# A change to a kernel

A Trainium2 kernel in raw Bass. Each change is traced through the code before it is run; then its result is given, and at the end why.

## The inputs

The reference program's inputs, by name, type and shape:

~~~text
L0_attn_x: float32 [4, 512, 128]
L0_attn_Wq: float32 [128, 128]
L0_attn_bq: float32 [128]
L0_attn_Wk: float32 [128, 128]
L0_attn_bk: float32 [128]
L0_attn_Wv: float32 [128, 128]
L0_attn_bv: float32 [128]
L0_ffn_W_enc: float32 [128, 256]
L0_ffn_b_enc: float32 [256]
L0_ffn_W_s2c: float32 [256, 64]
L0_ffn_b_s2c: float32 [64]
L0_ffn_Wr: float32 [64, 8]
L0_ffn_br: float32 [8]
L0_ffn_W1: float32 [8, 64, 128]
L0_ffn_b1: float32 [8, 128]
L0_ffn_W2: float32 [8, 128, 64]
L0_ffn_b2: float32 [8, 64]
L0_ffn_W_c2s: float32 [64, 256]
L0_ffn_b_c2s: float32 [256]
L0_ffn_W_dec: float32 [256, 128]
L0_ffn_b_dec: float32 [128]
L0_ffn_ln_g: float32 [128]
L0_ffn_ln_b: float32 [128]
~~~

## The kernel

This version passes the check below. Parts that the changes do not touch are left out, as marked.

~~~python
from contextlib import ExitStack
import concourse.bass as bass
from concourse import mybir
ALU = mybir.AluOpType
ACT = mybir.ActivationFunctionType
AX_X = mybir.AxisListType.X
F32 = mybir.dt.float32
BF16 = mybir.dt.bfloat16
# ... lines 9 to 15 stand in the diff
    W_enc, b_enc, W_s2c, b_s2c, Wr, br, W1, b1, W2, b2,
    W_c2s, b_c2s, W_dec, b_dec, ln_g, ln_b,
    out,
):
    B, S, D = x.shape
    H = W_enc.shape[1]
    M = W_s2c.shape[1]
    E = Wr.shape[1]
    EH = W1.shape[2]
    T = S // P
    TH = T // 2
    SH = S // 2
    HC = H // P
    assert D == P and EH == P and M == 64 and E == 8 and T * D == 512 and HC == 2
    SCALE = float(D) ** -0.5
# ... lines 31 to 33 left out
    x_dram = x.rearrange("b (p t) d -> b p t d", t=T)
    out_dram = out.rearrange("b (p t) d -> b p t d", t=T)
    gates_dram = [nc.dram_tensor(f"gates{b}", [E, S], F32) for b in range(B)]
    with ExitStack() as ctx:
        def sb(name, shape, dt=F32):
            return ctx.enter_context(nc.sbuf_tensor(name, shape, dt))
        def psum(name, shape):
            return ctx.enter_context(nc.psum_tensor(name, shape, F32))
        def sem(name):
            return ctx.enter_context(nc.semaphore(name))
        ident = sb("ident", [P, P])
        ones = sb("ones", [P, P])
        ones_bf = sb("ones_bf", [P, P], BF16)
        expert_no = sb("expert_no", [P, E])
        minus_half = sb("minus_half", [P, T])
# ... lines 49 to 55 stand in the diff
        wv_stats = sb("wv_stats", [P, 6])
        wv_mean = sb("wv_mean", [P, 2])
# ... lines 58 to 64 left out
        w_s2c = sb("w_s2c", [P, HC, M])
        b_cont = sb("b_cont", [P, 1])
# ... lines 67 to 86 left out
        x_in = sb("x_in", [P, B, T, D])
        x_mid = sb("x_mid", [P, B, T, D])
        x_out = sb("x_out", [P, B, T, D])
        xn = sb("xn", [P, 2, T, D])
        xnT = sb("xnT", [P, 2, S])
        yT = sb("yT", [P, 2, S])
# ... lines 93 to 102 left out
        cont = sb("cont", [P, 2, SH])
# ... lines 104 to 123 left out
        zn = sb("zn", [P, 2, T, D])
        LN_X, LN_ATT, LN_MID, LN_DEC, LN_Z = range(5)
        HALVES = [(0, TH), (TH, T)]
        def parts(n, b):
            if n in (LN_ATT, LN_MID):
                return HALVES
            if n == LN_X:
                return HALVES if b < 2 else [(0, T)]
            return HALVES if b == B - 1 else [(0, T)]
        def parts_done(n, b, i):
            return sum(len(parts(n, k)) for k in range(b)) + i + 1
        stats = sb("stats", [P, 5, 2, T, 6])
        mean_var = sb("mean_var", [P, 5, 2, T, 2])
# ... lines 137 to 142 stand in the diff
        ps_t = psum("ps_t", [P, S])
# ... lines 144 to 149 stand in the diff
            return (ps_c if b == 0 else ps_o)[:, c]
        def logit_banks(b):
            return ps_c if b == 0 else ps_o
        def hidden_banks(b, e):
            banks = ps_s if e // 2 % 2 == 0 else ps_o if b == B - 1 else ps_c
            return banks[:, :, e % 2 * SH:(e % 2 + 1) * SH]
        def gates_bank(b):
            return ps_a if b == B - 1 else ps_c[:, 1]
        def token_halves(ap):
            return ap.rearrange("p (h s) -> p h s", h=2)
        def decoded(b, t):
# ... lines 161 to 167 stand in the diff
        d_enc = sem("d_enc")
        d_s2c = sem("d_s2c")
# ... lines 170 to 181 left out
        g_ones = sem("g_ones")
        g_s2c = sem("g_s2c")
# ... lines 184 to 189 stand in the diff
        pe_bias = sem("pe_bias")
        pe_bcont = sem("pe_bcont")
        pe_bdec = sem("pe_bdec")
        pe_b2 = sem("pe_b2")
        pe_xnT = sem("pe_xnT")
        pe_y = sem("pe_y")
# ... lines 196 to 209 left out
        a_xnT = sem("a_xnT")
        a_wqk = sem("a_wqk")
        a_wa = sem("a_wa")
        a_y = sem("a_y")
        a_v = sem("a_v")
        a_exp = sem("a_exp")
        a_pT = sem("a_pT")
# ... lines 217 to 219 left out
        a_cont = sem("a_cont")
        a_e2 = sem("a_e2")
        a_gT = sem("a_gT")
# ... lines 223 to 228 stand in the diff
        v_bias = sem("v_bias")
        v_bias2 = sem("v_bias2")
# ... lines 231 to 237 left out
        v_xn = sem("v_xn")
# ... lines 239 to 245 left out
        v_diff = sem("v_diff")
        v_gate = sem("v_gate")
# ... lines 248 to 267 stand in the diff
                sp.dma_start(w_r[half * M:(half + 1) * M], Wr).then_inc(d_router, 16)
            sp.dma_start(br_all[:, :], br.partition_broadcast(P)).then_inc(d_router, 16)
            sp.dma_start(w2[:, :, :], W2.rearrange("e h m -> h e m")).then_inc(d_w2, 16)
            sp.dma_start(b2_rows[:, :], b2).then_inc(d_w2, 16)
            sp.dma_start(w_dec_raw[:, :, :], W_dec.rearrange("(c p) d -> p c d", p=P)).then_inc(d_dec, 16)
# ... lines 273 to 287 stand in the diff
                sp.dma_start(gates_dram[b].ap(), gateT[0:E, b % 2]).then_inc(d_gate_out, 16)
                sp.wait_ge(d_gate_out, 16 * (b + 1))
                if b >= 2:
                    sp.wait_ge(v_gated, E * (b - 1))
                for j in range(4):
                    two = slice(2 * j, 2 * j + 2)
                    sp.dma_start(gate_all[:, b % 2, two],
# ... lines 295 to 303 left out
        def _(pool):
# ... lines 305 to 311 left out
            nc.gpsimd.affine_select(out=centre[:, :], in_=centre[:, :], compare_op=ALU.not_equal, fill=1.0 - 1.0 / P,
                                    base=0, pattern=[[-1, P]], channel_multiplier=1).then_inc(g_centre, 1)
            nc.gpsimd.memset(inv_row[:, :], 1.0 / P).then_inc(g_centre, 1)
            nc.gpsimd.memset(ones[:, :], 1.0).then_inc(g_ones, 1)
            def inverse_std(n, b, i):
                t0, t1 = parts(n, b)[i]
# ... lines 318 to 323 stand in the diff
            nc.gpsimd.memset(ones_bf[:, :], 1.0).then_inc(g_ones, 1)
            for h in range(2):
                inverse_std(LN_X, 1, h)
            pool.wait_ge(d_s2c, 16)
            nc.gpsimd.tensor_scalar(w_s2c[:, :, :], w_s2c_raw[:, :, :], 0.5, None, ALU.mult).then_inc(g_s2c, 1)
# ... lines 329 to 331 left out
            for e in range(E):
                nc.gpsimd.memset(expert_no[:, e:e + 1], float(e)).then_inc(g_const, 1)
            nc.gpsimd.memset(gateT[:, :, :], 0.0).then_inc(g_zero_rows, 1)
            for h in range(2):
                inverse_std(LN_ATT, 0, h)
                inverse_std(LN_MID, 0, h)
            inverse_std(LN_X, 2, 0)
            for h in range(2):
# ... lines 340 to 377 stand in the diff
                                     ACT.Identity).then_inc(a_v, 1)
            def exps(b, t):
                act.wait_ge(v_max, T * b + t + 1)
                nc.scalar.activation(probs[:, b % 2, t], ps_s[:, t % 2], ACT.Exp, bias=neg_max[:, b % 2, t:t + 1],
                                     accum_out=prob_sum[:, b % 2, t:t + 1]).then_inc(a_exp, 1)
            def pT_out(b, t):
                act.wait_ge(pe_pT, T * b + t + 1)
                nc.scalar.activation(probsT[:, b % 2, t], ps_t[:, :].rearrange("p (k q) -> p k q", k=T),
                                     ACT.Identity).then_inc(a_pT, 1)
# ... lines 387 to 391 left out
            def hT_out(b):
                act.wait_ge(pe_hT, b + 1)
                nc.scalar.activation(hT[:, b % 2], ps_a[:, :], ACT.Identity).then_inc(a_hT, 1)
            def spike(b, c):
                act.wait_ge(pe_enc, HC * b + c + 1)
                nc.scalar.activation(spikes[:, b % 2, c], enc_bank(b, c), ACT.Tanh,
                                     bias=bias_half[:, c:c + 1], scale=0.5).then_inc(a_enc, 1)
            def cont_out(b):
# ... lines 400 to 406 stand in the diff
            def gate_out(b):
                act.wait_ge(pe_gT, b + 1)
                if b == 0:
                    act.wait_ge(g_zero_rows, 4)
                if b >= 2:
                    act.wait_ge(d_gate_out, 16 * (b - 1))
                nc.scalar.activation(gateT[0:E, b % 2], gates_bank(b)[0:E], ACT.Identity).then_inc(a_gT, 1)
            def moe_out(b):
                act.wait_ge(pe_moe, b + 1)
                nc.scalar.activation(moeT[:, b % 2], ps_t[:, 0:SH], ACT.Identity).then_inc(a_moe, 1)
            def spike2(b, c):
                act.wait_ge(pe_c2s, b + 1)
                nc.scalar.activation(spikes2[:, b % 2, c].rearrange("p (h s) -> p h s", h=2),
                                     ps_c[:, :, c * SH:(c + 1) * SH], ACT.Tanh,
                                     bias=bias_half[:, HC + c:HC + c + 1], scale=0.5).then_inc(a_c2s, 1)
            def spike2_last(h, c):
                b = B - 1
                act.wait_ge(pe_c2s, b + 1)
                nc.scalar.activation(spikes2[:, b % 2, c, h * SH:(h + 1) * SH], ps_c[:, h, c * SH:(c + 1) * SH],
                                     ACT.Tanh, bias=bias_half[:, HC + c:HC + c + 1], scale=0.5).then_inc(a_c2s, 1)
            def dec_square(b, i):
                if b == B - 1:
                    act.wait_ge(pe_dec, parts_done(LN_DEC, b, i))
                else:
                    act.wait_ge(v_z1, parts_done(LN_DEC, b, i))
# ... lines 432 to 441 stand in the diff
            xnT_out(0)
            y_out(0)
# ... lines 444 to 476 left out
            for b in range(2):
# ... lines 478 to 485 left out
                if b >= 1:
# ... lines 487 to 498 stand in the diff
                if more:
# ... lines 500 to 502 left out
                    values_out(m + 1)
# ... lines 504 to 522 stand in the diff
            dec_square(2, 0)
            moe_out(3)
            for h in range(2):
                for c in range(HC):
# ... lines 527 to 579 stand in the diff
                    pe.wait_ge(a_exp, T * b + t - 1)
                nc.tensor.matmul(ps_s[:, t % 2], yT[:, b % 2, t * P:(t + 1) * P], xnT[:, b % 2],
                                 start=True, stop=True).then_inc(pe_s, 1)
            def turn_probs(b, t):
# ... lines 584 to 589 stand in the diff
                    mm = nc.tensor.transpose(ps_t[:, k * P:(k + 1) * P], probs[:, b % 2, t, k * P:(k + 1) * P],
                                             ident[:, :])
                mm.then_inc(pe_pT, 1)
            def attend(b, t):
                pe.wait_ge(a_pT, T * b + t + 1)
                if t == 0:
                    pe.wait_ge(a_v, b + 1)
                if b >= 1 and t % TH == 0:
                    pe.wait_ge(v_mid, T * (b - 1) + t + TH)
                if b == B - 1 and t == 0:
                    pe.wait_ge(v_logit, B - 2)
                for k in range(T):
                    mm = nc.tensor.matmul(attn_out(t), probsT[:, b % 2, t, k], v[:, b % 2, k],
# ... lines 603 to 605 left out
            def turn_h(b):
# ... lines 607 to 611 left out
                for t in range(T):
                    mm = nc.tensor.transpose(ps_a[:, t * P:(t + 1) * P], hn[:, b % 2, t], ident[:, :])
                mm.then_inc(pe_hT, 1)
            def encode(b, c):
                pe.wait_ge(a_hT, b + 1)
                if c == 0:
# ... lines 618 to 621 left out
                    elif b < B - 1:
# ... lines 623 to 625 left out
                nc.tensor.matmul(enc_bank(b, c), w_enc[:, c * P:(c + 1) * P], hT[:, b % 2],
# ... lines 627 to 637 stand in the diff
            def route(b):
                pe.wait_ge(a_cont, b + 1)
                if b == 0:
                    pe.wait_ge(d_router, 48)
                for u in range(TH):
                    for h in range(2):
                        half = slice(h * M, (h + 1) * M)
                        mm = nc.tensor.matmul(logit_banks(b)[:, h, u * E:(u + 1) * E],
                                              cont[half, b % 2, u * P:(u + 1) * P], w_r[half, :], start=True, stop=True)
                mm.then_inc(pe_logit, 1)
            def turn_gates(b):
                pe.wait_ge(v_gate, 9 * (b + 1))
                for t in range(T):
                    mm = nc.tensor.transpose(gates_bank(b)[0:E, t * P:(t + 1) * P], gate[:, b % 2, t], ident[:, :])
                mm.then_inc(pe_gT, 1)
            def hidden_pair(b, p):
                if p == 0:
                    if b == 0:
                        pe.wait_ge(d_w1, 32)
                    elif b >= 2:
                        pe.wait_ge(v_gated, E * (b - 1) + 6)
                if p == 1:
                    if b == B - 1:
                        pe.wait_ge(v_logit, B)
                    else:
                        pe.wait_ge(a_gT, b + 1)
                        if b >= 1:
                            pe.wait_ge(v_z1, b)
                            pe.wait_ge(a_dec_square, T * b)
                if p >= 2:
                    pe.wait_ge(v_gated, E * b + 2 * (p - 1))
                for e in range(2 * p, 2 * p + 2):
                    for h in range(2):
                        half = slice(h * M, (h + 1) * M)
                        mm = nc.tensor.matmul(hidden_banks(b, e)[:, h], w1[half, e], cont[half, b % 2],
                                              start=True, stop=True)
                mm.then_inc(pe_h, 1)
# ... lines 675 to 686 left out
            def expert_out(b, e):
                pe.wait_ge(v_gated, E * b + e + 1)
                for h in range(2):
                    mm = nc.tensor.matmul(ps_t[h * M:(h + 1) * M, 0:SH], w2[:, e], gated[:, e, h * SH:(h + 1) * SH],
# ... lines 691 to 693 left out
            def to_spikes(b):
# ... lines 695 to 700 left out
                for c in range(HC):
                    for h in range(2):
                        half = slice(h * M, (h + 1) * M)
                        mm = nc.tensor.matmul(ps_c[:, h, c * SH:(c + 1) * SH], w_c2s[half, c * P:(c + 1) * P],
                                              moeT[half, b % 2], start=True, stop=True)
                mm.then_inc(pe_c2s, 1)
            def decode(b, t):
                if b == 0 and t == 0:
                    pe.wait_ge(v_bdec, 7)
                if b < B - 1 and t == 0:
                    pe.wait_ge(a_c2s, HC * (b + 1))
                nc.tensor.matmul(decoded(b, t), ones_bf[:, :], b_dec_stack[:, :], start=True, stop=False)
                for c in range(HC):
                    mm = nc.tensor.matmul(decoded(b, t), spikes2[:, b % 2, c, t * P:(t + 1) * P], w_dec[:, c],
                                          start=False, stop=(c == HC - 1))
# ... lines 716 to 723 stand in the diff
            scores(0, 0)
            scores(0, 1)
            project_v(0)
            pe.wait_ge(d_rows, 16 * 5)
            nc.tensor.transpose(ps_c[:, 0, 0:ROWS], bias_rows[:, :], ident[0:ROWS, 0:ROWS]).then_inc(pe_bias, 1)
# ... lines 729 to 738 left out
            for h in range(2):
                for c in range(HC):
                    mm = nc.tensor.matmul(ps_c[h * M:(h + 1) * M, 1, 0:1], w_s2c[:, c], ones[:, 0:1],
# ... lines 742 to 764 left out
            for e in range(E):
                mm = nc.tensor.matmul(ps_c[0:E, 1, 0:M], b1_diag[:, e], w2[:, e], start=(e == 0), stop=(e == E - 1))
            mm.then_inc(pe_b2, 1)
# ... lines 768 to 773 left out
            turn_x(2)
# ... lines 775 to 783 stand in the diff
                turn_probs(m, 0)
                scores(m, 2)
                if b >= 1:
                    decode(b - 1, 0)
# ... lines 788 to 793 stand in the diff
                    decode(b - 1, 3)
                attend(m, 1)
# ... lines 796 to 802 stand in the diff
                    project_y(m + 1)
                attend(m, 3)
                hidden_pair(b, 0)
                hidden_pair(b, 1)
                if more:
                    project_v(m + 1)
# ... lines 809 to 825 left out
                to_cont(n)
# ... lines 827 to 838 stand in the diff
            expert_biases(2)
# ... lines 840 to 849 stand in the diff
            expert_out(2, 6)
            expert_out(2, 7)
# ... lines 852 to 865 stand in the diff
            for h in range(2):
                pe.wait_ge(a_c2s, HC * (B - 1) + HC * (h + 1))
                for t in range(*HALVES[h]):
                    decode(B - 1, t)
        @block.vector
        def _(dve):
            def statistics(n, b, i, source):
                t0, t1 = parts(n, b)[i]
# ... lines 874 to 876 left out
                for t in range(t0, t1):
                    dve.wait_ge(v_stats[n], T * b + t + 1)
                    nc.vector.bn_aggr(mean_var[:, n, b % 2, t], stats[:, n, b % 2, t]).then_inc(v_mv[n], 1)
                dve.wait_ge(v_mv[n], T * b + t1)
                nc.vector.tensor_scalar(var_eps[:, n, b % 2, part], mean_var[:, n, b % 2, part, 1], EPS, None,
                                        ALU.add).then_inc(v_veps[n], 1)
            def normed(n, b, i, source, result, done):
                t0, t1 = parts(n, b)[i]
                dve.wait_ge(g_rstd[n], parts_done(n, b, i))
                for t in range(t0, t1):
                    nc.vector.tensor_scalar(result(t), source(t), mean_var[:, n, b % 2, t, 0:1], inv(n, b, t),
                                            ALU.subtract, ALU.mult).then_inc(done, 1)
# ... lines 889 to 896 stand in the diff
                    normed(LN_X, b, i, lambda t: x_in[:, b, t], lambda t: xn[:, b % 2, t], v_xn)
            def row_max(b, t):
                dve.wait_ge(pe_s, T * b + t + 1)
                nc.vector.tensor_reduce(neg_max[:, b % 2, t:t + 1], ps_s[:, t % 2], AX_X, ALU.max,
                                        negate=True).then_inc(v_max, 1)
            def attn_var(b, h):
                dve.wait_ge(a_exp, T * b + TH * (h + 1))
# ... lines 904 to 920 left out
            def router_top(b):
                i = b % 2
                dve.wait_ge(pe_logit, b + 1)
                if b == 0:
                    dve.wait_ge(d_router, 48)
                nc.vector.tensor_tensor(logits[:, i].rearrange("p (r u) e -> p r u e", r=2),
                                        logit_banks(b)[:, :, 0:2 * E].rearrange("p r (u e) -> p r u e", u=2),
                                        br_all[:, :].unsqueeze(1).unsqueeze(1).to_broadcast([P, 2, 2, E]),
                                        ALU.add).then_inc(v_logit, 1)
                dve.wait_ge(v_logit, b + 1)
                for t in range(T):
                    nc.vector.max(top[:, i, t], logits[:, i, t]).then_inc(v_top, 1)
                dve.wait_ge(v_top, T * (b + 1))
                nc.vector.tensor_tensor(top_diff[:, i], top[:, i, :, 1], top[:, i, :, 0],
                                        ALU.subtract).then_inc(v_diff, 1)
                for t in range(T):
                    nc.vector.max_index(top_no[:, i, t], top[:, i, t], logits[:, i, t]).then_inc(v_topno, 1)
# ... lines 938 to 960 left out
            def gate_hidden(b, e):
                dve.wait_ge(pe_h, E // 2 * b + e // 2 + 1)
                dve.wait_ge(d_gate_in[b % 2][e // 2], 16 * (b // 2 + 1))
                if e == 0 and b >= 1:
                    dve.wait_ge(pe_moe, b)
                nc.vector.scalar_tensor_tensor(token_halves(gated[:, e]), hidden_banks(b, e), b1_minus[:, e:e + 1],
                                               token_halves(gate_all[:, b % 2, e]),
                                               ALU.max, ALU.mult).then_inc(v_gated, 1)
            def dec_scale(b, i):
                t0, t1 = parts(LN_DEC, b)[i]
                if b == B - 1:
                    dve.wait_ge(a_dec_square, T * b + t1)
                else:
                    dve.wait_ge(pe_dec, parts_done(LN_DEC, b, i))
                if b == 0:
                    dve.wait_ge(d_ln, 32)
                bank = (ps_a if b == B - 1 and i else ps_t)[:, :] if b == B - 1 else ps_c[:, 0]
                nc.vector.tensor_tensor(z1[:, b % 2, t0:t1], bank[:, t0 * P:t1 * P].rearrange("p (t d) -> p t d", d=D),
                                        g_all[:, :].unsqueeze(1).to_broadcast([P, t1 - t0, D]),
                                        ALU.mult).then_inc(v_z1, 1)
            def dec_var(b, i):
                t0, t1 = parts(LN_DEC, b)[i]
                dve.wait_ge(a_dec_square, T * b + t1)
                nc.vector.tensor_scalar(var_eps[:, LN_DEC, b % 2, t0:t1], dec_square_sum[:, b % 2, t0:t1], 1.0 / D, EPS,
                                        ALU.mult, ALU.add).then_inc(v_veps[LN_DEC], 1)
            def z_stats(b, i):
                dve.wait_ge(g_rstd[LN_DEC], parts_done(LN_DEC, b, i))
                dve.wait_ge(v_z1, parts_done(LN_DEC, b, i))
                t0, t1 = parts(LN_Z, b)[i]
                for t in range(t0, t1):
                    nc.vector.scalar_tensor_tensor(z[:, b % 2, t], z1[:, b % 2, t], inv(LN_DEC, b, t), b_all[:, :],
# ... lines 992 to 1013 stand in the diff
            x_norm(1)
            dve.wait_ge(pe_bias, 1)
            nc.vector.tensor_copy(bias_cols[:, :], ps_c[:, 0, 0:ROWS]).then_inc(v_bias, 1)
            dve.wait_ge(v_bias, 1)
            nc.vector.tensor_scalar(bias_half[:, 0:HC], bias_cols[:, R_ENC:R_ENC + HC], 0.5, None,
                                    ALU.mult).then_inc(v_bias2, 1)
            nc.vector.tensor_scalar(bias_half[:, HC:2 * HC], bias_cols[:, R_C2S:R_C2S + HC], 0.5, None,
                                    ALU.mult).then_inc(v_bias2, 1)
# ... lines 1022 to 1045 left out
            nc.vector.tensor_scalar(b1_minus[:, :], bias_cols[:, R_B1:R_B1 + E], -1.0, None, ALU.mult).then_inc(v_b1, 1)
# ... lines 1047 to 1049 left out
            row_max(1, 2)
            mid_norm(0, 0)
            mid_stats(0, 1)
            row_max(1, 3)
# ... lines 1054 to 1065 stand in the diff
            dve.wait_ge(v_bdec, 2)
            nc.vector.tensor_tensor(b_dec_rest[:, :], b_dec_sum[:, :], b_dec_hi[:, :], ALU.subtract).then_inc(v_bdec, 1)
# ... lines 1068 to 1072 left out
            nc.vector.tensor_tensor(b_dec_stack[64:65], b_dec_rest[64:65], b_dec_mid[64:65], ALU.subtract).then_inc(
                v_bdec, 1)
            attn_var(1, 1)
# ... lines 1076 to 1086 stand in the diff
                if b >= 1:
                    router_top(b)
                row_max(m, 2)
                if b >= 1:
                    router_gates(b)
                row_max(m, 3)
                if b >= 1:
                    dec_scale(b - 1, 0)
                attn_var(m, 0)
                if b >= 1:
                    dec_var(b - 1, 0)
                mid_stats(m, 0)
# ... lines 1099 to 1104 stand in the diff
                mid_stats(m, 1)
                gate_hidden(b, 2)
                gate_hidden(b, 3)
# ... lines 1108 to 1156 stand in the diff
        "L0_ffn_ln_g", "L0_ffn_ln_b"]
def kernel(**inputs):
# ... lines 1159 to 1173 left out
~~~

## The check

Each version is built for the chip and then run in the instruction-level simulator with its race detector on. The run must end, and the outputs must be finite and agree with the reference within bounds. A version can fail by a data race, a semaphore race, a deadlock, NaN or inf, wrong values, a read of memory that it has not written, or a refusal by the build. The simulator fills memory that was never written with NaN and refuses most reads of bytes that still belong to an earlier tile.

## Change 1, to the kernel above

~~~diff
--- before.py
+++ after.py
@@ -9,7 +9,7 @@
 U32 = mybir.dt.uint32
 P = 128
 EPS = 1e-5
-WARM_UP = 13
+WARM_UP = 9
 def attention_moe_block(
     nc: bass.Bass,
     x, Wq, bq, Wk, bk, Wv, bv,
@@ -49,7 +49,8 @@
         centre = sb("centre", [P, P])
         inv_row = sb("inv_row", [1, P])
         w_qkv = sb("w_qkv", [P, 3, D])
-        b_qkv = sb("b_qkv", [1, 3, D])
+        b_qk = sb("b_qk", [P, 2])
+        bv_row = sb("bv_row", [1, D])
         w_qkT = sb("w_qkT", [P, 2, D])
         w_a = sb("w_a", [P, D])
         wv = sb("wv", [P, D])
@@ -137,6 +138,8 @@
         eps_term = sb("eps_term", [P, 2, T])
         var_eps = sb("var_eps", [P, 5, 2, T])
         rstd = sb("rstd", [P, 5, 2, T])
+        minus_mean = sb("minus_mean", [P, 2, T])
+        mean_rstd = sb("mean_rstd", [P, 2, T])
         warm = sb("warm", [P, 1])
         zeros = sb("zeros", [P, 4 * P], BF16)
         ps_s = psum("ps_s", [P, 2, S])
@@ -144,6 +147,12 @@
         ps_a = psum("ps_a", [P, S])
         ps_o = psum("ps_o", [P, 2, S])
         ps_c = psum("ps_c", [P, 2, S])
+        def xnT_halves(b):
+            return [(ps_a, 0, S)] if b else [(ps_a, 0, SH), (ps_t, SH, S)]
+        def y_halves(b):
+            return [(ps_a, 0, S)] if b else [(ps_o[:, 0], 0, SH), (ps_o[:, 1], SH, S)]
+        def cont_bank(b):
+            return ps_a if b else ps_t
         def attn_out(t):
             return ps_o[:, t // TH, t % TH * P:(t % TH + 1) * P]
         def enc_bank(b, c):
@@ -161,7 +170,7 @@
             if b == B - 1 and t >= TH:
                 return ps_a[:, t * P:(t + 1) * P]
             return (ps_t if b == B - 1 else ps_c[:, 0])[:, t * P:(t + 1) * P]
-        d_x = [sem(f"d_x{b}") for b in range(B)]
+        d_x = [[sem(f"d_x{b}{i}") for i in range(1 if b else 2)] for b in range(B)]
         d_qk = sem("d_qk")
         d_wv = sem("d_wv")
         d_rows = sem("d_rows")
@@ -184,6 +193,8 @@
         g_zero_rows = sem("g_zero_rows")
         g_warm = sem("g_warm")
         g_rstd = [sem(f"g_rstd{n}") for n in range(5)]
+        g_mean = sem("g_mean")
+        g_out = sem("g_out")
         pe_wqk = sem("pe_wqk")
         pe_wa = sem("pe_wa")
         pe_wv = sem("pe_wv")
@@ -223,6 +234,7 @@
         a_moe = sem("a_moe")
         a_c2s = sem("a_c2s")
         a_dec_square = sem("a_dec_square")
+        a_zn = sem("a_zn")
         v_zeros = sem("v_zeros")
         v_wv = sem("v_wv")
         v_wdec = sem("v_wdec")
@@ -248,20 +260,22 @@
         v_gated = sem("v_gated")
         v_z1 = sem("v_z1")
         v_z = sem("v_z")
-        v_zn = sem("v_zn")
+        v_mean = sem("v_mean")
+        v_zc = sem("v_zc")
         v_out = sem("v_out")
         block = ctx.enter_context(nc.Block())
         @block.sync
         def _(sp):
             def row(vec, n=1):
                 return vec.rearrange("(a d) -> a d", a=n)
-            sp.dma_start(x_in[:, 0], x_dram[0]).then_inc(d_x[0], 16)
+            for i, (t0, t1) in enumerate(HALVES):
+                sp.dma_start(x_in[:, 0, t0:t1], x_dram[0, :, t0:t1]).then_inc(d_x[0][i], 16)
             sp.dma_start(bias_rows[R_ENC:R_ENC + HC, :], row(b_enc, HC)).then_inc(d_rows, 16)
             sp.dma_start(bias_rows[R_C2S:R_C2S + HC, :], row(b_c2s, HC)).then_inc(d_rows, 16)
             sp.dma_start(bias_rows[R_B1:R_B1 + E, :], b1).then_inc(d_rows, 16)
             for half in range(2):
                 sp.dma_start(bias_rows[R_S2C:R_S2C + 1, half * M:(half + 1) * M], row(b_s2c)).then_inc(d_rows, 16)
-            sp.dma_start(x_in[:, 1], x_dram[1]).then_inc(d_x[1], 16)
+            sp.dma_start(x_in[:, 1], x_dram[1]).then_inc(d_x[1][0], 16)
             sp.dma_start(w_s2c_raw[:, :, :], W_s2c.rearrange("(c p) m -> p c m", p=P)).then_inc(d_s2c, 16)
             sp.dma_start(w_enc[:, :], W_enc).then_inc(d_enc, 16)
             for half in range(2):
@@ -273,15 +287,18 @@
             sp.dma_start(b_dec_row[:, :], row(b_dec)).then_inc(d_dec, 16)
             for half in range(2):
                 sp.dma_start(w1[half * M:(half + 1) * M], W1.rearrange("e m h -> m e h")).then_inc(d_w1, 16)
-            sp.dma_start(x_in[:, 2], x_dram[2]).then_inc(d_x[2], 16)
+            sp.dma_start(x_in[:, 2], x_dram[2]).then_inc(d_x[2][0], 16)
             for half in range(2):
                 sp.dma_start(w_c2s[half * M:(half + 1) * M], W_c2s).then_inc(d_c2s, 16)
             sp.dma_start(g_all[:, :], ln_g.partition_broadcast(P)).then_inc(d_ln, 16)
             sp.dma_start(b_all[:, :], ln_b.partition_broadcast(P)).then_inc(d_ln, 16)
-            sp.dma_start(x_in[:, 3], x_dram[3]).then_inc(d_x[3], 16)
+            sp.dma_start(x_in[:, 3], x_dram[3]).then_inc(d_x[3][0], 16)
             def store(b, i):
                 t0, t1 = parts(LN_Z, b)[i]
-                sp.wait_ge(v_out, parts_done(LN_Z, b, i))
+                if b < B - 1:
+                    sp.wait_ge(g_out, b + 1)
+                else:
+                    sp.wait_ge(v_out, t1)
                 sp.dma_start(out_dram[b, :, t0:t1], x_out[:, b, t0:t1]).then_inc(d_out, 16)
             for b in range(B):
                 sp.wait_ge(a_gT, b + 1)
@@ -318,6 +335,14 @@
                 part = (slice(None), n, b % 2, slice(t0, t1))
                 pool.wait_ge(v_veps[n], parts_done(n, b, i))
                 nc.gpsimd.tensor_tensor(rstd[part], var_eps[part], minus_half[:, t0:t1], ALU.pow).then_inc(g_rstd[n], 1)
+            def minus_means(b):
+                pool.wait_ge(g_rstd[LN_Z], b + 1)
+                pool.wait_ge(v_mean, b + 1)
+                nc.gpsimd.tensor_tensor(mean_rstd[:, b % 2], minus_mean[:, b % 2], rstd[:, LN_Z, b % 2],
+                                        ALU.mult).then_inc(g_mean, 1)
+            def z_add(b):
+                pool.wait_ge(a_zn, T * (b + 1))
+                nc.gpsimd.tensor_tensor(x_out[:, b], zn[:, b % 2], x_mid[:, b], ALU.add).then_inc(g_out, 1)
             pool.wait_ge(g_const, 1)
             for h in range(2):
                 inverse_std(LN_X, 0, h)
@@ -340,38 +365,51 @@
                 inverse_std(LN_ATT, 1, h)
                 inverse_std(LN_MID, 1, h)
             inverse_std(LN_X, 3, 0)
-            for b in range(B):
+            for b in range(2):
                 m = b + 2
-                if m < B:
-                    inverse_std(LN_ATT, m, 0)
+                inverse_std(LN_ATT, m, 0)
                 if b >= 1:
                     inverse_std(LN_DEC, b - 1, 0)
-                if m < B:
-                    inverse_std(LN_MID, m, 0)
-                    inverse_std(LN_ATT, m, 1)
+                inverse_std(LN_MID, m, 0)
+                inverse_std(LN_ATT, m, 1)
                 if b >= 1:
                     inverse_std(LN_Z, b - 1, 0)
-                if m < B:
-                    inverse_std(LN_MID, m, 1)
-            for h in range(2):
-                inverse_std(LN_DEC, B - 1, h)
-                inverse_std(LN_Z, B - 1, h)
+                    minus_means(b - 1)
+                inverse_std(LN_MID, m, 1)
+                if b >= 1:
+                    z_add(b - 1)
+            for b in range(1, 3):
+                inverse_std(LN_DEC, b, 0)
+                inverse_std(LN_Z, b, 0)
+                minus_means(b)
+                if b == 1:
+                    z_add(b)
+            inverse_std(LN_DEC, B - 1, 0)
+            inverse_std(LN_DEC, B - 1, 1)
+            inverse_std(LN_Z, B - 1, 0)
+            inverse_std(LN_Z, B - 1, 1)
+            z_add(2)
         @block.scalar
         def _(act):
             def w_out():
                 act.wait_ge(pe_wqk, 1)
-                nc.scalar.activation(w_qkT[:, :, :], ps_c[:, 0, 0:2 * D].rearrange("p (i d) -> p i d", i=2),
-                                     ACT.Identity).then_inc(a_wqk, 1)
+                act.wait_ge(d_qk, 64)
+                for i in range(2):
+                    nc.scalar.activation(w_qkT[:, i], ps_c[:, 0, i * D:(i + 1) * D], ACT.Identity,
+                                         bias=b_qk[:, i:i + 1], scale=float(P)).then_inc(a_wqk, 1)
                 act.wait_ge(pe_wa, 1)
-                nc.scalar.activation(w_a[:, :], ps_c[:, 1, 0:D], ACT.Identity, scale=SCALE).then_inc(a_wa, 1)
+                nc.scalar.activation(w_a[:, :], ps_c[:, 1, 0:D], ACT.Identity, scale=SCALE / P ** 2).then_inc(a_wa, 1)
             def xnT_out(b):
-                act.wait_ge(pe_xnT, b + 1)
-                if b == 0:
-                    act.wait_ge(g_ones, 1)
-                nc.scalar.activation(xnT[:, b % 2], ps_a[:, :], ACT.Identity, bias=ones[:, 0:1]).then_inc(a_xnT, 1)
+                for i, (bank, s0, s1) in enumerate(xnT_halves(b)):
+                    act.wait_ge(pe_xnT, b + i + (b > 0) + 1)
+                    if b == 0:
+                        act.wait_ge(g_ones, 1)
+                    nc.scalar.activation(xnT[:, b % 2, s0:s1], bank[:, s0:s1], ACT.Identity,
+                                         bias=ones[:, 0:1]).then_inc(a_xnT, 1)
             def y_out(b):
-                act.wait_ge(pe_y, b + 1)
-                nc.scalar.activation(yT[:, b % 2], ps_a[:, :], ACT.Identity).then_inc(a_y, 1)
+                for i, (bank, s0, s1) in enumerate(y_halves(b)):
+                    act.wait_ge(pe_y, b + i + (b > 0) + 1)
+                    nc.scalar.activation(yT[:, b % 2, s0:s1], bank[:, s0:s1], ACT.Identity).then_inc(a_y, 1)
             def values_out(b):
                 act.wait_ge(pe_v, b + 1)
                 nc.scalar.activation(v[:, b % 2], (ps_a[:, :] if b else ps_o[:, 1]).rearrange("p (t d) -> p t d", t=T),
@@ -400,7 +438,7 @@
                 act.wait_ge(pe_cont, b + 1)
                 if b == 0:
                     act.wait_ge(v_bcont, 1)
-                nc.scalar.activation(cont[:, b % 2], ps_a[:, 0:SH], ACT.Identity, bias=b_cont[:, :]).then_inc(a_cont, 1)
+                nc.scalar.activation(cont[:, b % 2], cont_bank(b)[:, 0:SH], ACT.Identity, bias=b_cont[:, :]).then_inc(a_cont, 1)
             def second_exp(b):
                 act.wait_ge(v_diff, b + 1)
                 nc.scalar.activation(e2[:, b % 2], top_diff[:, b % 2], ACT.Exp).then_inc(a_e2, 1)
@@ -432,10 +470,18 @@
                 for t in range(*parts(LN_DEC, b)[i]):
                     nc.scalar.activation(dec_squares[:, b % 2, t], decoded(b, t), ACT.Square,
                                          accum_out=dec_square_sum[:, b % 2, t:t + 1]).then_inc(a_dec_square, 1)
-            for i, (weight, bias) in enumerate(((Wq, bq), (Wk, bk), (Wv, bv))):
-                arrived = d_wv if i == 2 else d_qk
-                act.dma_start(w_qkv[:, i], weight).then_inc(arrived, 16)
-                act.dma_start(b_qkv[:, i], bias.rearrange("(a d) -> a d", a=1)).then_inc(arrived, 16)
+            def z_norm(b):
+                act.wait_ge(g_mean, b + 1)
+                act.wait_ge(g_rstd[LN_Z], b + 1)
+                for t in range(T):
+                    nc.scalar.activation(zn[:, b % 2, t], z[:, b % 2, t], ACT.Identity, bias=mean_rstd[:, b % 2, t:t + 1],
+                                         scale=rstd[:, LN_Z, b % 2, t:t + 1]).then_inc(a_zn, 1)
+            for i, weight in enumerate((Wq, Wk)):
+                act.dma_start(w_qkv[:, i], weight).then_inc(d_qk, 16)
+            for i, bias in enumerate((bq, bk)):
+                act.dma_start(b_qk[:, i:i + 1], bias.rearrange("(d a) -> d a", a=1)).then_inc(d_qk, 16)
+            act.dma_start(w_qkv[:, 2], Wv).then_inc(d_wv, 16)
+            act.dma_start(bv_row[:, :], bv.rearrange("(a d) -> a d", a=1)).then_inc(d_wv, 16)
             act.wait_ge(g_warm, 1)
             nc.scalar.activation(warm[:, :], warm[:, :], ACT.Exp).then_inc(a_warm, 1)
             w_out()
@@ -487,12 +533,12 @@
                     second_exp(b)
                 exps(m, 2)
                 pT_out(m, 1)
+                gate_out(b)
                 exps(m, 3)
                 if b >= 1:
                     dec_square(b - 1, 0)
                 pT_out(m, 2)
                 attn_squares(m, 0)
-                gate_out(b)
                 if more:
                     xnT_out(m + 1)
                 pT_out(m, 3)
@@ -504,19 +550,22 @@
                 hT_out(n)
                 spike(n, 0)
                 spike(n, 1)
+                if b >= 1:
+                    z_norm(b - 1)
                 moe_out(b)
                 cont_out(n)
-            hT_out(3)
             for c in range(HC):
                 spike2(1, c)
+            hT_out(3)
             second_exp(2)
+            gate_out(2)
             spike(3, 0)
             spike(3, 1)
-            gate_out(2)
             dec_square(1, 0)
             cont_out(3)
             second_exp(3)
             gate_out(3)
+            z_norm(1)
             moe_out(2)
             for c in range(HC):
                 spike2(2, c)
@@ -527,53 +576,64 @@
                     spike2_last(h, c)
             for h in range(2):
                 dec_square(B - 1, h)
+            z_norm(2)
         @block.tensor
         def _(pe):
             def fold_weights():
                 pe.wait_ge(g_centre, 2)
                 pe.wait_ge(d_qk, 64)
                 for i in range(2):
-                    nc.tensor.matmul(ps_c[:, 0, i * D:(i + 1) * D], w_qkv[:, i], centre[:, :], start=True, stop=False)
-                    mm = nc.tensor.matmul(ps_c[:, 0, i * D:(i + 1) * D], b_qkv[:, i], inv_row[:, :],
-                                          start=False, stop=True)
+                    mm = nc.tensor.matmul(ps_c[:, 0, i * D:(i + 1) * D], w_qkv[:, i], centre[:, :],
+                                          start=True, stop=True)
                 mm.then_inc(pe_wqk, 1)
                 pe.wait_ge(d_wv, 32)
-                nc.tensor.matmul(ps_o[:, 0, 0:D], centre[:, :], w_qkv[:, 2], start=True, stop=False)
-                nc.tensor.matmul(ps_o[:, 0, 0:D], inv_row[:, :], b_qkv[:, 2], start=False, stop=True).then_inc(pe_wv, 1)
-                pe.wait_ge(a_wqk, 1)
+                nc.tensor.matmul(ps_s[:, 1, 0:D], centre[:, :], w_qkv[:, 2], start=True, stop=False)
+                nc.tensor.matmul(ps_s[:, 1, 0:D], inv_row[:, :], bv_row[:, :], start=False, stop=True).then_inc(pe_wv, 1)
+                pe.wait_ge(a_wqk, 2)
                 nc.tensor.matmul(ps_c[:, 1, 0:D], w_qkT[:, 0], w_qkT[:, 1], start=True, stop=True).then_inc(pe_wa, 1)
+            def warm_up(count):
+                for _ in range(count):
+                    nc.tensor.matmul(ps_t[:, :], zeros[:, 0:P], zeros[:, :], start=True, stop=True)
             def turn_x(b):
-                pe.wait_ge(v_xn, T * (b + 1))
                 if b == 0:
                     pe.wait_ge(g_const, 2)
                 elif b == 1:
-                    pe.wait_ge(a_y, 1)
+                    pe.wait_ge(a_y, 2)
                 elif b == 2:
                     pe.wait_ge(a_hT, 1)
                 else:
                     pe.wait_ge(a_v, 3)
-                for t in range(T):
-                    mm = nc.tensor.transpose(ps_a[:, t * P:(t + 1) * P], xn[:, b % 2, t], ident[:, :])
-                mm.then_inc(pe_xnT, 1)
+                for bank, s0, s1 in xnT_halves(b):
+                    for t in range(s0 // P, s1 // P):
+                        pe.wait_ge(v_xn, T * b + t + 1)
+                        mm = nc.tensor.transpose(bank[:, t * P:(t + 1) * P], xn[:, b % 2, t], ident[:, :])
+                    mm.then_inc(pe_xnT, 1)
             def project_y(b):
-                pe.wait_ge(a_xnT, b + 1)
                 if b == 0:
                     pe.wait_ge(a_wa, 1)
-                if b == 2:
-                    pe.wait_ge(a_cont, 1)
-                nc.tensor.matmul(ps_a[:, :], w_a[:, :], xnT[:, b % 2], start=True, stop=True).then_inc(pe_y, 1)
+                for i, (bank, s0, s1) in enumerate(y_halves(b)):
+                    pe.wait_ge(a_xnT, b + i + (b > 0) + 1)
+                    nc.tensor.matmul(bank[:, s0:s1], w_a[:, :], xnT[:, b % 2, s0:s1],
+                                     start=True, stop=True).then_inc(pe_y, 1)
             def project_v(b):
                 if b == 0:
                     pe.wait_ge(v_wv, 3)
+                    pe.wait_ge(a_y, 2)
                 else:
-                    pe.wait_ge(a_y, b + 1)
+                    pe.wait_ge(a_y, b + 2)
                 for t in range(T):
                     mm = nc.tensor.matmul((ps_a if b else ps_o[:, 1])[:, t * P:(t + 1) * P],
                                           xnT[:, b % 2, t * P:(t + 1) * P], wv[:, :], start=True, stop=True)
                 mm.then_inc(pe_v, 1)
             def scores(b, t):
-                if t == 0:
-                    pe.wait_ge(a_y, b + 1)
+                if b == 0 and t == 0:
+                    pe.wait_ge(a_xnT, 2)
+                if b == 0:
+                    pe.wait_ge(a_y, t // TH + 1)
+                elif t == 0:
+                    pe.wait_ge(a_y, b + 2)
+                if b == 0 and t == 1:
+                    pe.wait_ge(v_wv, 3)
                 if b == B - 1 and t < 2:
                     pe.wait_ge(v_gated, 6)
                 elif T * b + t >= 2:
@@ -584,6 +644,8 @@
                 pe.wait_ge(a_exp, T * b + t + 1)
                 if T * b + t >= 1:
                     pe.wait_ge(a_pT, T * b + t)
+                if t == 0 and b == 2:
+                    pe.wait_ge(a_cont, 1)
                 if t == 0 and b == B - 1:
                     pe.wait_ge(a_moe, 1)
                 for k in range(T):
@@ -627,11 +689,11 @@
                                  start=True, stop=True).then_inc(pe_enc, 1)
             def to_cont(b):
                 if b == 0:
-                    pe.wait_ge(a_xnT, 3)
+                    pe.wait_ge(a_pT, 2 * T)
                 for c in range(HC):
                     pe.wait_ge(a_enc, HC * b + c + 1)
                     for h in range(2):
-                        mm = nc.tensor.matmul(ps_a[h * M:(h + 1) * M, 0:SH], w_s2c[:, c],
+                        mm = nc.tensor.matmul(cont_bank(b)[h * M:(h + 1) * M, 0:SH], w_s2c[:, c],
                                               spikes[:, b % 2, c, h * SH:(h + 1) * SH],
                                               start=(c == 0), stop=(c == HC - 1))
                 mm.then_inc(pe_cont, 1)
@@ -716,8 +778,7 @@
                 if any(t == t1 - 1 for _, t1 in parts(LN_DEC, b)):
                     mm.then_inc(pe_dec, 1)
             pe.wait_ge(v_zeros, 1)
-            for _ in range(WARM_UP):
-                nc.tensor.matmul(ps_t[:, :], zeros[:, 0:P], zeros[:, :], start=True, stop=True)
+            warm_up(WARM_UP)
             fold_weights()
             turn_x(0)
             project_y(0)
@@ -775,9 +836,9 @@
             to_cont(0)
             project_y(2)
             route(0)
-            project_v(2)
             scores(2, 0)
             scores(2, 1)
+            project_v(2)
             for b in range(2):
                 n, m = b + 1, b + 2
                 more = m + 1 < B
@@ -788,6 +849,7 @@
                     decode(b - 1, 1)
                 attend(m, 0)
                 turn_probs(m, 1)
+                turn_gates(b)
                 scores(m, 3)
                 if b >= 1:
                     decode(b - 1, 2)
@@ -796,7 +858,6 @@
                 turn_probs(m, 2)
                 if more:
                     turn_x(m + 1)
-                turn_gates(b)
                 attend(m, 2)
                 turn_probs(m, 3)
                 if more:
@@ -827,12 +888,12 @@
                 to_spikes(b)
                 route(n)
             turn_h(3)
+            hidden_pair(2, 0)
             for t in range(T):
                 decode(1, t)
+            turn_gates(2)
             encode(3, 0)
             encode(3, 1)
-            turn_gates(2)
-            hidden_pair(2, 0)
             to_cont(3)
             hidden_pair(2, 1)
             route(3)
@@ -840,10 +901,10 @@
             expert_out(2, 0)
             expert_out(2, 1)
             hidden_pair(2, 2)
+            turn_gates(3)
             expert_out(2, 2)
             expert_out(2, 3)
             hidden_pair(2, 3)
-            turn_gates(3)
             expert_out(2, 4)
             expert_out(2, 5)
             hidden_pair(3, 0)
@@ -852,14 +913,16 @@
             hidden_pair(3, 1)
             to_spikes(2)
             expert_biases(3)
-            for t in range(T):
-                decode(2, t)
             expert_out(3, 0)
             expert_out(3, 1)
             hidden_pair(3, 2)
+            decode(2, 0)
+            decode(2, 1)
             expert_out(3, 2)
             expert_out(3, 3)
             hidden_pair(3, 3)
+            decode(2, 2)
+            decode(2, 3)
             for e in range(4, E):
                 expert_out(3, e)
             to_spikes(3)
@@ -889,8 +952,8 @@
             def inv(n, b, t):
                 return rstd[:, n, b % 2, t:t + 1]
             def x_stats(b):
-                dve.wait_ge(d_x[b], 16)
                 for i in range(len(parts(LN_X, b))):
+                    dve.wait_ge(d_x[b][0 if b else i], 16)
                     statistics(LN_X, b, i, lambda t: x_in[:, b, t])
             def x_norm(b):
                 for i in range(len(parts(LN_X, b))):
@@ -992,22 +1055,28 @@
                                                    ALU.mult, ALU.add).then_inc(v_z, 1)
                 dve.wait_ge(v_z, T * b + t1)
                 statistics(LN_Z, b, i, lambda t: z[:, b % 2, t])
-            def z_norm(b, i):
-                normed(LN_Z, b, i, lambda t: z[:, b % 2, t], lambda t: zn[:, b % 2, t], v_zn)
-            def z_add(b, i):
-                t0, t1 = parts(LN_Z, b)[i]
-                dve.wait_ge(v_zn, T * b + t1)
-                nc.vector.tensor_tensor(x_out[:, b, t0:t1], zn[:, b % 2, t0:t1], x_mid[:, b, t0:t1],
-                                        ALU.add).then_inc(v_out, 1)
+            def z_means(b):
+                nc.vector.tensor_scalar(minus_mean[:, b % 2], mean_var[:, LN_Z, b % 2, :, 0], -1.0, None,
+                                        ALU.mult).then_inc(v_mean, 1)
+            def z_centre(i):
+                for t in range(*parts(LN_Z, B - 1)[i]):
+                    nc.vector.tensor_scalar(zn[:, (B - 1) % 2, t], z[:, (B - 1) % 2, t],
+                                            mean_var[:, LN_Z, (B - 1) % 2, t, 0:1], None, ALU.subtract).then_inc(v_zc, 1)
+            def z_add(i):
+                dve.wait_ge(g_rstd[LN_Z], parts_done(LN_Z, B - 1, i))
+                for t in range(*parts(LN_Z, B - 1)[i]):
+                    dve.wait_ge(v_zc, t + 1)
+                    nc.vector.scalar_tensor_tensor(x_out[:, B - 1, t], zn[:, (B - 1) % 2, t], inv(LN_Z, B - 1, t),
+                                                   x_mid[:, B - 1, t], ALU.mult, ALU.add).then_inc(v_out, 1)
             nc.vector.memset(zeros[:, :], 0.0).then_inc(v_zeros, 1)
             x_stats(0)
             x_norm(0)
             dve.wait_ge(pe_wv, 1)
-            nc.vector.bn_stats(wv_stats[:, :], ps_o[:, 0, 0:D]).then_inc(v_wv, 1)
+            nc.vector.bn_stats(wv_stats[:, :], ps_s[:, 1, 0:D]).then_inc(v_wv, 1)
             dve.wait_ge(v_wv, 1)
             nc.vector.bn_aggr(wv_mean[:, :], wv_stats[:, :]).then_inc(v_wv, 1)
             dve.wait_ge(v_wv, 2)
-            nc.vector.tensor_scalar(wv[:, :], ps_o[:, 0, 0:D], wv_mean[:, 0:1], None, ALU.subtract).then_inc(v_wv, 1)
+            nc.vector.tensor_scalar(wv[:, :], ps_s[:, 1, 0:D], wv_mean[:, 0:1], None, ALU.subtract).then_inc(v_wv, 1)
             x_stats(1)
             row_max(0, 0)
             row_max(0, 1)
@@ -1054,12 +1123,12 @@
             mid_norm(0, 1)
             x_stats(2)
             attn_var(1, 0)
-            x_norm(2)
             dve.wait_ge(pe_bdec, 1)
             nc.vector.tensor_copy(b_dec_sum[:, :], ps_c[:, 0, 0:D]).then_inc(v_bdec, 1)
             dve.wait_ge(pe_b2, 1)
             dve.wait_ge(g_zero_rows, 3)
             nc.vector.tensor_tensor(b2_plus[0:E, :], ps_c[0:E, 1, 0:M], b2_rows[:, :], ALU.add).then_inc(v_b2, 1)
+            x_norm(2)
             mid_stats(1, 0)
             dve.wait_ge(v_bdec, 1)
             nc.vector.tensor_copy(b_dec_hi[:, :], b_dec_sum[:, :]).then_inc(v_bdec, 1)
@@ -1076,11 +1145,11 @@
             mid_norm(1, 0)
             mid_stats(1, 1)
             mid_norm(1, 1)
+            x_stats(3)
             router_top(0)
+            row_max(2, 0)
             router_gates(0)
-            row_max(2, 0)
             row_max(2, 1)
-            x_stats(3)
             x_norm(3)
             for b in range(2):
                 m = b + 2
@@ -1099,6 +1168,7 @@
                 attn_var(m, 1)
                 if b >= 1:
                     z_stats(b - 1, 0)
+                    z_means(b - 1)
                 mid_norm(m, 0)
                 gate_hidden(b, 0)
                 gate_hidden(b, 1)
@@ -1108,49 +1178,41 @@
                 mid_norm(m, 1)
                 for e in range(4, E):
                     gate_hidden(b, e)
-                if b >= 1:
-                    z_norm(b - 1, 0)
                 if m + 1 < B:
                     row_max(m + 1, 0)
                     row_max(m + 1, 1)
-                if b >= 1:
-                    z_add(b - 1, 0)
             router_top(2)
             router_gates(2)
             dec_scale(1, 0)
             dec_var(1, 0)
             z_stats(1, 0)
+            z_means(1)
+            router_top(3)
             gate_hidden(2, 0)
             gate_hidden(2, 1)
-            router_top(3)
-            gate_hidden(2, 2)
-            gate_hidden(2, 3)
             router_gates(3)
-            for e in range(4, E):
+            for e in range(2, E):
                 gate_hidden(2, e)
-            z_norm(1, 0)
-            z_add(1, 0)
+            for e in range(4):
+                gate_hidden(3, e)
+            for e in range(4, 6):
+                gate_hidden(3, e)
             dec_scale(2, 0)
-            gate_hidden(3, 0)
-            gate_hidden(3, 1)
+            for e in range(6, E):
+                gate_hidden(3, e)
             dec_var(2, 0)
-            gate_hidden(3, 2)
-            gate_hidden(3, 3)
-            for e in range(4, E):
-                gate_hidden(3, e)
             z_stats(2, 0)
+            z_means(2)
             dec_var(B - 1, 0)
             dec_scale(B - 1, 0)
-            z_norm(2, 0)
-            z_add(2, 0)
             dec_var(B - 1, 1)
+            dec_scale(B - 1, 1)
             z_stats(B - 1, 0)
-            dec_scale(B - 1, 1)
-            z_norm(B - 1, 0)
+            z_centre(0)
             z_stats(B - 1, 1)
-            z_add(B - 1, 0)
-            z_norm(B - 1, 1)
-            z_add(B - 1, 1)
+            z_add(0)
+            z_centre(1)
+            z_add(1)
 _INS = ["L0_attn_x", "L0_attn_Wq", "L0_attn_bq", "L0_attn_Wk", "L0_attn_bk", "L0_attn_Wv", "L0_attn_bv",
         "L0_ffn_W_enc", "L0_ffn_b_enc", "L0_ffn_W_s2c", "L0_ffn_b_s2c", "L0_ffn_Wr", "L0_ffn_br", "L0_ffn_W1",
         "L0_ffn_b1", "L0_ffn_W2", "L0_ffn_b2", "L0_ffn_W_c2s", "L0_ffn_b_c2s", "L0_ffn_W_dec", "L0_ffn_b_dec",
~~~

### Trace

1. Hunks in order.
- WARM_UP goes from 13 to 9.
- `b_qkv` is split into `b_qk` [P,2] and `bv_row`. `minus_mean` and `mean_rstd` [P,2,T] are new.
- Helpers `xnT_halves`, `y_halves` and `cont_bank` spread batch 0 over ps_a, ps_t and ps_o.
- `d_x` becomes nested. `g_mean, g_out, a_zn, v_mean, v_zc` are added and `v_zn` goes.
- SP: x[0] loads in halves, and `store` waits on g_out or v_out.
- Pool: `minus_means`, `z_add` and a new tail order.
- ACT: `w_out` with bias, split `xnT_out`/`y_out`, `z_norm`, earlier `gate_out`.
- PE: fold in ps_s[1], split turns, moved waits, moved turn_gates, decode and hidden pairs.
- DVE: new z path and reordering.

2. Weight fold. Formerly the product was W^T·centre + b/P. Now ACT computes `scale=float(P)` times W^T·centre, plus `b_qk`, which is P times the old value. The next scale `SCALE / P ** 2` removes P·P. d_qk reaches 4·16 = 64 (two weights, two biases), and both PE and ACT wait 64. d_wv reaches 32. `a_wqk` counts 2 and PE waits 2. The bias is [P,1] fp32 per partition, a legal ACT operand. Equal value.

3. Is ps_s[:,1] safe for Wv? DVE reads it until v_wv = 3. scores(0,0) writes bank ps_s[0], and scores(0,1) has `pe.wait_ge(v_wv, 3)` before writing ps_s[1]. That line closes it.

4. Batch 0 halves. turn_x(0): t=0,1 to ps_a, inc pe_xnT 1; t=2,3 to ps_t, inc 2. ACT waits 1 then 2. project_y waits a_xnT 1 then 2 and writes ps_o[0] columns 0:256, then ps_o[1] columns 256:512, so ACT reading one bank meets no PE write to it. Batch 1: `b+i+(b>0)+1` = 3; batch 2: 4; batch 3: 5. The a_y counts match with `b + 2`. scores(0,0) reads all of xnT and waits a_xnT 2; yT columns follow `t // TH + 1`. project_v(0) overwrites ps_o[1] after a_y 2. turn_probs(0,0) overwrites ps_t after a_xnT 2. turn_x(1) waits a_y 2, later on ACT than both xnT reads. No overlap is left here.

5. cont(0) in ps_t. to_cont(0) waits a_pT 8. Could PE wait for a pT_out that ACT issues after cont_out(0)? The printed PE sequence from to_cont(0) on has no batch 1 attend, so attend(1,3), which itself waits a_pT 8, stands earlier. The new wait adds nothing that can block. The next ps_t writer is turn_probs(2,0), with `if t == 0 and b == 2: pe.wait_ge(a_cont, 1)`. project_y(2) writes ps_a after a_xnT 4; cont no longer sits there, so the removed a_cont wait is not missed.

6. scores(2,0), scores(2,1) before project_v(2). They wait a_exp 7 and 8, from batch 1, and a_y 4. Neither needs values_out(2). On DVE row_max(2,0) now precedes router_gates(0). It needs pe_s 9, given after route(0). router_gates(0) needs a_e2 1. The old DVE order put both row maxima behind router_gates(0), so in the unchanged ACT list second_exp(0) must precede exps(2,0). No cycle.

7. turn_gates(b) earlier in the loop. b=0: v_gate 9 arrives before row_max(2,1). b=1: DVE runs router_top(1), row_max(3,2), router_gates(1); ACT has second_exp(1) before exps(3,2), and scores(3,2) is issued before turn_gates(1). gate_out(1) follows pT_out(3,1), matched by turn_probs(3,1) before turn_gates(1). exps(3,3) needs scores(3,3), issued next. Bank ps_c[1]: spike2(0) read it, and decode(0,0) already waited a_c2s 2. decode uses ps_c[0], a different bank. The order holds.

8. x_norm(2) now sits behind pe_bdec and pe_b2. PE issues both before turn_x(2), so they do not need x_norm(2). turn_x waits v_xn T·b+t+1 per tile, and v_xn counts tiles.

9. PE tail. hidden_pair(2,0) goes to ps_s after v_gated 14, covering experts 4 and 5 of batch 1. decode(1) in ps_c[0] waits a_c2s 4; turn_gates(2) in ps_c[1] follows it. hidden_pair(2,1) covers ps_c after a_gT 3, v_z1 2, a_dec_square 8; ACT reaches dec_square(1,0) before cont_out(3). turn_gates(3) writes ps_a after v_gate 36, behind route(3), which waited a_cont 4. DVE issues router_gates(3) after gate_hidden(2,1), whose hidden pair and gates need nothing later. Then hidden_pair(2,2) needs v_gated 18. Reachable.

10. decode(2) between experts of batch 3. Batch 3 hidden banks are ps_s and ps_o, and the experts' open group is in ps_t. The Trainium skill's PSUM page says a first matmul clears bits for its own bank and quadrants only, so decode in ps_c[0] leaves that sum alone. DVE dec_scale(2,0) follows gate_hidden(3,5); it needs decode(2,3), behind hidden_pair(3,3), needing v_gated 28. That is met by expert 3. ACT dec_square(2,0) precedes moe_out(3), so to_spikes(3), fed by moeT, comes after both readers of ps_c[0].

11. z path on three engines. minus_mean·rstd as bias and rstd as scale gives (z−mean)·rstd; Pool adds x_mid, all in SBUF. a_zn: 4, 8, 12. g_mean: 1, 2, 3. Pool b=1: LN_MID(3,1) comes before z_add(0), so DVE and ACT are fed before Pool waits on z_norm(0). Tail: z_add(1) precedes LN_DEC(3,0). z_add(2) is last, after every inverse that DVE needs. minus_means(2) needs v_mean 3, which DVE gives before dec_var(3,0).

12. Slot reuse. Does z_centre overwrite zn[:,1] while Pool z_add(1) reads? z_stats(3,0) waits g_rstd[LN_DEC] 4, incremented by Pool after z_add(1). The GPSIMD page lets cores run apart, but each core reaches LN_DEC(3,0) only after its share of z_add(1), and completion joins all eight. z[:,1] and rstd[LN_Z,1] are covered by the a_zn 8 wait inside z_add(1). Slot 0: z_add(0) waited a_zn 4 before LN_DEC(2), which gates z_stats(2) through g_rstd[LN_DEC] 3; z_norm(2) waits g_mean 3. mean_rstd slot 0 is likewise free.

13. Last batch. z_centre gives v_zc 1..4; z_add waits t+1 and g_rstd[LN_Z] 4 or 5. v_out counts 2 then 4, matching `sp.wait_ge(v_out, t1)`. g_out 3 comes from z_add(2). dec_scale(3,1) waits a_dec_square 16, so ACT has left ps_a. SP's exact store places are left out; assumed is that every store waits on work that needs no later SP gate transfer.

14. Loads. x_stats(0) waits d_x[0][i] for the half it reads; b=1 uses index 0 for both halves. Space change is small.

15. No fault is found. The riskiest new access is z_centre on zn[:,1] against Pool, closed by `dve.wait_ge(g_rstd[LN_DEC], parts_done(LN_DEC, b, i))`. Residual doubt lies in unprinted waits on a_xnT, a_y or d_x. The forecast is a pass.

Verdict before the run: it passes the check (chance of passing: 84 in 100).

### Result

The version passed the check. It also gave the right result on a Trainium2 chip.

## Why change 1 passed

A near version failed with a semaphore race:

~~~text
SemaphoreRace: DVE (I-1211) waits for semaphore $100 d_x0 >= 16, which can be met by SP (I-52) (incremented it to 16) and also by SP (I-53) (incremented it to 32): on hardware the wait may pass after either.
~~~

From that version to this one:

~~~diff
--- before.py
+++ after.py
@@ -171,5 +171,5 @@
                 return ps_a[:, t * P:(t + 1) * P]
             return (ps_t if b == B - 1 else ps_c[:, 0])[:, t * P:(t + 1) * P]
-        d_x = [sem(f"d_x{b}") for b in range(B)]
+        d_x = [[sem(f"d_x{b}{i}") for i in range(1 if b else 2)] for b in range(B)]
         d_qk = sem("d_qk")
         d_wv = sem("d_wv")
@@ -269,6 +269,6 @@
             def row(vec, n=1):
                 return vec.rearrange("(a d) -> a d", a=n)
-            for t0, t1 in HALVES:
-                sp.dma_start(x_in[:, 0, t0:t1], x_dram[0, :, t0:t1]).then_inc(d_x[0], 16)
+            for i, (t0, t1) in enumerate(HALVES):
+                sp.dma_start(x_in[:, 0, t0:t1], x_dram[0, :, t0:t1]).then_inc(d_x[0][i], 16)
             sp.dma_start(bias_rows[R_ENC:R_ENC + HC, :], row(b_enc, HC)).then_inc(d_rows, 16)
             sp.dma_start(bias_rows[R_C2S:R_C2S + HC, :], row(b_c2s, HC)).then_inc(d_rows, 16)
@@ -276,5 +276,5 @@
             for half in range(2):
                 sp.dma_start(bias_rows[R_S2C:R_S2C + 1, half * M:(half + 1) * M], row(b_s2c)).then_inc(d_rows, 16)
-            sp.dma_start(x_in[:, 1], x_dram[1]).then_inc(d_x[1], 16)
+            sp.dma_start(x_in[:, 1], x_dram[1]).then_inc(d_x[1][0], 16)
             sp.dma_start(w_s2c_raw[:, :, :], W_s2c.rearrange("(c p) m -> p c m", p=P)).then_inc(d_s2c, 16)
             sp.dma_start(w_enc[:, :], W_enc).then_inc(d_enc, 16)
@@ -288,10 +288,10 @@
             for half in range(2):
                 sp.dma_start(w1[half * M:(half + 1) * M], W1.rearrange("e m h -> m e h")).then_inc(d_w1, 16)
-            sp.dma_start(x_in[:, 2], x_dram[2]).then_inc(d_x[2], 16)
+            sp.dma_start(x_in[:, 2], x_dram[2]).then_inc(d_x[2][0], 16)
             for half in range(2):
                 sp.dma_start(w_c2s[half * M:(half + 1) * M], W_c2s).then_inc(d_c2s, 16)
             sp.dma_start(g_all[:, :], ln_g.partition_broadcast(P)).then_inc(d_ln, 16)
             sp.dma_start(b_all[:, :], ln_b.partition_broadcast(P)).then_inc(d_ln, 16)
-            sp.dma_start(x_in[:, 3], x_dram[3]).then_inc(d_x[3], 16)
+            sp.dma_start(x_in[:, 3], x_dram[3]).then_inc(d_x[3][0], 16)
             def store(b, i):
                 t0, t1 = parts(LN_Z, b)[i]
@@ -954,5 +954,5 @@
             def x_stats(b):
                 for i in range(len(parts(LN_X, b))):
-                    dve.wait_ge(d_x[b], 16 if b else 16 * (i + 1))
+                    dve.wait_ge(d_x[b][0 if b else i], 16)
                     statistics(LN_X, b, i, lambda t: x_in[:, b, t])
             def x_norm(b):
~~~

The split load of `x_in[:, 0]` is where this could most easily have broken. SP starts two transfers with no wait between them, and DVE wants to begin on the first half alone.

The near version put both on one semaphore, `.then_inc(d_x[0], 16)`, and waited `16 if b else 16 * (i + 1)`, so 16 for half 0 and 32 for half 1. The message says the wait on `d_x0 >= 16` can be met by SP (I-52) and also by SP (I-53). These are the two half loads, the only increments of `d_x0`, and DVE (I-1211) is the wait before `statistics` of half 0. The wait for 32 needs both transfers and is not named.

The deciding rule is in the message: one wait must not be satisfiable by either of two unordered increments. The DMA page supplies the mechanism: engines post +1 each, completion is not FIFO, and two DMAs in flight on one semaphore can fill each other's count. Half 0 could therefore be read before all of it landed.

The passing version gives each half its own semaphore, `d_x[0][i]`, with `dve.wait_ge(d_x[b][0 if b else i], 16)`. Only the transfer of that half can raise it to 16. Batches 1 to 3 have one load and one semaphore each.

The trace in hindsight. The forecast was right. Step 14 holds the deciding fact, that `x_stats(0)` waits `d_x[0][i]` for the half it reads. It gives one line and never asks what a shared count of 16 and 32 would do, while step 15 ranks `zn[:,1]` as the riskiest access. Step 5 places `attend(1,3)` by lines left out, and step 13 assumes where the stores stand. The pass settles those doubts for the simulator; the right result on the chip is one outcome and does not prove every order. Step 15's doubt over unprinted waits on `a_xnT`, `a_y` or `d_x` closes in the same way.

To carry over. When one DMA load is split so that a consumer can start on the first part, check that each part in flight has its own semaphore, because a wait for 16 on a shared one can be met by the other part's increments.
